# A change to a kernel

A Trainium2 kernel in raw Bass. Each change is traced through the code before it is run; then its result is given, and at the end why.

## The kernel

This version passes the check below. Parts that the changes do not touch are left out, as marked.

~~~python
from contextlib import ExitStack
import numpy as np
import concourse.bass as bass
from concourse import mybir
F32 = mybir.dt.float32
F32R = mybir.dt.float32r
BF16 = mybir.dt.bfloat16
ALU = mybir.AluOpType
ACT = mybir.ActivationFunctionType
AX_X = mybir.AxisListType.X
P = 128
SEQS, SEQ, D = 16, 256, 128
# ... lines 13 to 36 left out
class Event:
# ... lines 38 to 42 left out
    def at(self, s, i=None):
        done = s * self.per_step + (self.per_step if i is None else i + 1)
        return self.sem, done * self.unit
# ... lines 46 to 56 left out
    def wait_ge(self, sem, value):
        if value > self.met.get(sem, 0):
            self.met[sem] = value
            self.engine.wait_ge(sem, value)
def two_layers(nc, A, out):
    pe, act, dve, pool, sp = nc.tensor, nc.scalar, nc.vector, nc.gpsimd, nc.sync
    with ExitStack() as ctx:
# ... lines 64 to 67 left out
        def event(name, per_step=1, unit=1):
            return Event(semaphore(name), per_step, unit)
# ... lines 70 to 110 left out
        half_power = sb("half_power", [P, 2, TILES])
# ... lines 112 to 116 left out
        mv = sb("mv", [P, 2, TILES, 2])
        ve = sb("ve", [P, 2, 2, TILES])
        rstd = sb("rstd", [P, 2, 2, TILES])
        shift = sb("shift", [P, 2, 2, TILES])
# ... lines 121 to 127 left out
        mr0 = sb("mr0", [P, TILES, E0])
        wr0 = sb("wr0", [P, E0, TILES])
        wt0 = sb("wt0", [E0, TOK])
        qka = sb("qka", [P, 2, TOK])
        qks = sb("qks", [P, 2, TOK])
        rtmp = sb("rtmp", [P, 2, TOK])
        qr = sb("qr", [P, PAIRS, TOK])
        kr = sb("kr", [P, PAIRS, TOK])
        vr = sb("vr", [P, TILES, HEADS, DH])
        nmax = sb("nmax", [P, 3, 4])
        pw = sb("pw", [P, 2, 4, SEQ])
        pt = sb("pt", [P, 2, 8, P])
        den = sb("den", [P, 3, 4])
        rden = sb("rden", [P, TILES, HEADS])
        atc = sb("atc", [P, 4, TOK])
        hid = pw[:, :, :, :].rearrange("p r (a b) k -> p (r a) (b k)", b=2)
        z0r = y1r
        lay = pt[:, 1, 4:8, :].rearrange("p a q -> p (a q)")
        wden = pt[0:HEADS, 0, 4:8, :].rearrange("p a q -> p (a q)")
        acc0 = lay
        out0 = [[(y0r if s else x1s)[:, :, :].rearrange("p t d -> p (t d)"),
                 pt[:, 0, 4:8, :].rearrange("p a q -> p (a q)")] for s in range(STEPS)]
        def rows_of(ap):
            return ap.rearrange("p (t d) -> p t d", d=D)
        z1r = orow = rows_of(wide[:, 3, :])
        er1 = sb("er1", [P, TILES * E1])
        sc1 = sb("sc1", [P, TILES, E1])
        ch1 = sb("ch1", [P, TILES, E1])
        top = sb("top", [P, TILES * GROUPS, 8])
        gs1 = sb("gs1", [P, TILES, GROUPS])
        gt1, eq1 = (er1[:, h * 64:(h + 1) * 64].rearrange("p (t e f) -> p t e f", e=GROUPS, f=GROUPS)
                    for h in range(2))
        rk1 = sb("rk1", [P, TILES * GROUPS])
        gm1 = sb("gm1", [P, TILES * GROUPS])
        mk1 = sb("mk1", [P, TILES, E1])
        mr1 = sb("mr1", [P, TILES, E1])
        sm1 = sb("sm1", [P, TILES])
        wr1 = sb("wr1", [P, TILES, E1])
        wt1 = sb("wt1", [E1, TOK])
        def half_pt(r):
            return pt[:, r, 0:4, :].rearrange("p a q -> p (a q)")
        ut = [[wide[:, 3, :], atc[:, 3, :]] if s else [half_pt(0), half_pt(1)] for s in range(STEPS)]
        kk = [(pw[:, 0, :, :] if s else qks[:, :, :].rearrange("p a (b k) -> p (a b) k", k=SEQ)).rearrange(
            "p (g j) k -> p g j k", g=G) for s in range(STEPS)]
        qa1, qs1 = qka, qks
        vrow = [rtmp[:, g, :].rearrange("p (b e) -> p b e", e=GE) for g in range(G)]
        gu = sb("gu", [P, 2, TOK])
        y1f = [pw[:, 1, 2:4, :].rearrange("p a k -> p (a k)") if s else gu[:, 0, :] for s in range(STEPS)]
        bs = gu[:, 1, :]
        sgl = wide[:, 0:3, :]
        hh = [atc[:, n, :] for n in range(3)] + [
            pt[:, n // 2, 4 * (n % 2):4 * (n % 2) + 4, :].rearrange("p a q -> p (a q)") for n in range(3)]
        ps = ctx.enter_context(nc.psum_tensor("ps", [P, 8, 512], F32))
        scratch0 = nc.dram_tensor("scratch0", (E0, TOK), F32).ap()
        scratch2 = nc.dram_tensor("scratch2", (HEADS, TOK), F32).ap()
        scratch1 = nc.dram_tensor("scratch1", (E1, TOK), F32).ap()
        def bank(k):
            return ps[:, k, :]
        SCORE_RING = (2, 3, 4, 5, 6)
        VALUE_BANK = 1
        TURN_BANKS = (0, 7)
        UPS0 = (4, 5)
        UPS1 = (0, 1, 4, 5)
        ACC = 7
        DOWNS0 = (0, 1)
        def score_bank(u, par):
            return SCORE_RING[(2 * u + par) % 5]
        def affine(s, i):
            return qa1[:, i, :] if s else bank((6, 2)[i])
        def columns0(s):
            return yc[0 if s == 0 else 1]
        def columns1(s):
            return yc[1 if s == LAST else 0]
        LOADED = {n: semaphore("w_" + n) for n in weights}
        X = [event("x_even", 1, 16), event("x_odd", 1, 16)]
        OUT = event("out", 1, 16)
        SCRATCH0, SCRATCH1, SCRATCH2 = (event(n, 1, 16) for n in ("scratch0", "scratch1", "scratch2"))
        DEN_WIDE = event("den_wide", 2, 16)
        WB = [semaphore(f"wb{k}") for k in range(RING)]
        STAGED = [semaphore(f"staged{k}") for k in range(2)]
# ... lines 208 to 213 stand in the diff
            "y0_turned", "z0_turned", "y1_turned", "z1_turned"))
        Y0_HIGH, Y0_LOW, Y1_COLS, Y1_HIGH, Y1_LOW = (event(n) for n in (
            "y0_high", "y0_low", "y1_cols", "y1_high", "y1_low"))
        Z0_HIGH, Z0_COLS, Z0_LOW, Z1_HIGH, Z1_COLS, Z1_LOW = (event(n) for n in (
            "z0_high", "z0_cols", "z0_low", "z1_high", "z1_cols", "z1_low"))
        WQK_SPLIT, WV_SPLIT, UVW_SPLIT = event("wqk_split"), event("wv_split"), event("uvw_split")
        PROJECTED, SWAPPED, STRAIGHT, TURNED_K, TURNED_Q, ROPED_K, ROPED = (event(n, PAIRS) for n in (
            "projected", "swapped", "straight", "turned_k", "turned_q", "roped_k", "roped"))
        VALUES, VALUE_ROWS = event("values", TILES), event("value_rows", TILES)
        SCORES, MAXIMA, INVERTED, WEIGHED, OUT_COLS = (event(n, UNITS) for n in (
            "scores", "maxima", "inverted", "weighed", "out_cols"))
        EXPS, TRANSPOSED, PT = (event(n, 2 * UNITS) for n in ("exps", "transposed", "pt"))
        DEN_TURNED, DEN_COPIED, NORMALISED = event("den_turned"), event("den_copied"), event("normalised", PAIRS)
        LOGITS0, LOGITS0_ROWS, LOGITS0_LESS, EXP0, WEIGHTS0, WEIGHTS0_TURNED, WT0 = (event(n) for n in (
            "logits0", "logits0_rows", "logits0_less", "exp0", "weights0", "weights0_turned", "wt0"))
        UP0, GELU, DOWN0 = (event(n, 2 * (E0 + 1)) for n in ("up0", "gelu", "down0"))
        WEIGHTED0, ADDED0 = event("weighted0", E0), event("added0", E0 - 2)
        ATTENTION_OUT, JOINED0 = event("attention_out"), event("joined0")
        LAY0, ROWS0, X1, X1S = event("lay0"), event("rows0"), event("x1"), event("x1s")
        LOGITS1, TANH1, WEIGHTS1, WEIGHTS1_TURNED, WT1 = (
            event(n) for n in ("logits1", "tanh1", "weights1", "weights1_turned", "wt1"))
        UV, UV_SILU, AFFINE, SWAPPED1, TURNED1, ROPED1 = (event(n, k) for n, k in (
            ("uv", 3), ("uv_silu", 3), ("affine", 2), ("swapped1", 2), ("turned1", 2), ("roped1", 2)))
        V1, V1_BIASED, V1_SILU, QK1, KERNEL1, KV1, GATED = (event(n, 2) for n in (
            "v1", "v1_biased", "v1_silu", "qk1", "kernel1", "kv1", "gated"))
        GATE, SILU, UP, HH_WEIGHED, DOWN = (event(n, CH1 + 1) for n in (
            "gate", "silu", "up", "hh_weighed", "down"))
        HH_POOL, HH_DVE = event("hh_pool", CH1 - 2), event("hh_dve", 2)
        GATED_OUT, LAY1, ROWS1, OUT_ROWS = event("gated_out"), event("lay1"), event("rows1"), event("out_rows")
        HIGH, LOW = event("high"), event("low", 13)
        DVE_OWN, POOL_OWN = Chain(semaphore("dve_own")), Chain(semaphore("pool_own"))
        def wb_layer0(k, s):
            return WB[k], 16 * (s + 1) + 64 * max(0, s - 1)
        def wb_layer1(n, s):
            return WB[n % RING], 16 * min(s + 2, STEPS) + 64 * s + 32 * (n // RING + 1)
        def hh_event(s, c):
            if c < 0:
                return HH_WEIGHED.at(s, 0)
            return HH_POOL.at(s, c) if c < CH1 - 2 else HH_DVE.at(s, c - (CH1 - 2))
        def spread(ap, dims):
            return bass.AP(tensor=ap.tensor, offset=ap.offset, ap=[list(ap.ap[0])] + [list(d) for d in dims])
        def seqs(ap):
            return ap.rearrange("p (g t) -> p g t", g=G)
        def table(rope, i):
            return spread(rope[:, i, :], [(0, G), (1, SEQ)])
        first_loads = ["cols", "wqk", "wv", "rope0", "rw0", "gw", "w1"]
        load_order = first_loads + [n for n in weights if n not in first_loads]
        def load(engine, name):
            t, src = weights[name]
            engine.dma_start(t[tuple(slice(None) for _ in t.shape)], src).then_inc(LOADED[name], 16)
        staged = [("sgu", 0)] + [(n, c) for n in ("eg", "eu") for c in range(0, CH1, 4)]
        SPLIT_RW0, SPLIT_W1, SPLIT_STAGED = 0, 1, 4
        def staging(n):
            name, c = staged[n]
            chunks = 2 if name == "sgu" else 4
            half = gu[:, n % 2, :].rearrange("p (c k) -> p c k", k=P)[:, 0:chunks, :]
            src = A["sgu"] if name == "sgu" else A[name][:, c:c + 4, :]
            parts = [sgu[:, part, :, :] if name == "sgu" else {"eg": eg, "eu": eu}[name][:, part, c:c + 4, :]
                     for part in range(2)]
            return half, src, parts
        def sp_program():
            w = Waits(sp)
            sp.dma_start(xin[:, 0, :, :], A["x"][0]).then_inc(*X[0].one)
            for n, name in enumerate(load_order):
                if n % 2 == 0:
                    load(sp, name)
            sp.dma_start(xin[:, 1, :, :], A["x"][1]).then_inc(*X[1].one)
            def stage(n):
                if n >= 2:
                    w.wait_ge(*LOW.at(0, SPLIT_STAGED + n - 2))
                half, src, _ = staging(n)
                sp.dma_start(half, src).then_inc(STAGED[n % 2], 16)
            def weights_layer0_out(s):
                if s:
                    w.wait_ge(*WEIGHTS0.at(s))
                else:
                    w.wait_ge(*WT0.at(s))
                for k in range(RING):
                    w.wait_ge(*(wb_layer0(k, 0) if s == 1 else wb_layer1(RING + k, s - 2)) if s else (WB[k], 0))
                if s:
# ... lines 294 to 378 left out
        def pe_program():
# ... lines 380 to 384 left out
            def turn_rows(src, k, done, emptied):
# ... lines 386 to 388 left out
                m.then_inc(*done.one)
# ... lines 390 to 841 left out
        def act_program():
# ... lines 843 to 846 left out
            def copy(dst, src, done):
                act.activation(dst, src, ACT.Copy).then_inc(*done.one)
            def affine_cols(k, g, b, high, done):
                w.wait_ge(LOADED["cols"], 16)
                for dst, e in ((zc[:, 0, :], high), (bank(k), done)):
                    act.activation(dst, bank(k), ACT.Identity, bias=cols[:, b:b + 1],
                                   scale=cols[:, g:g + 1]).then_inc(*e.one)
            def y0_high(s, k):
                w.wait_ge(*Y0_TURNED.at(s))
                copy(columns0(s)[:, 0, :], bank(k), Y0_HIGH)
            def y1_cols(s, k):
                w.wait_ge(*Y1_TURNED.at(s))
                if s == 0:
                    w.wait_ge(*LOW.at(0, SPLIT_STAGED + len(staged) - 1))
                copy(y1f[s], bank(k), Y1_COLS)
            def y1_high(s):
                w.wait_ge(*Y1_COLS.at(s))
                if s < LAST:
                    w.wait_ge(*UP.at(s - 1))
                copy(columns1(s)[:, 0, :], y1f[s], Y1_HIGH)
            def z0_cols(s, k):
                w.wait_ge(*Z0_TURNED.at(s))
                affine_cols(k, C_LN0G, C_LN0B, Z0_HIGH, Z0_COLS)
            def z1_cols(s, k):
                w.wait_ge(*Z1_TURNED.at(s))
                affine_cols(k, C_LN1G, C_LN1B, Z1_HIGH, Z1_COLS)
            def value_rows(s, t, k):
                w.wait_ge(*VALUES.at(s, t))
                w.wait_ge(*WEIGHED.at(s - 1))
                copy(vr[:, t, :, 0:DH], bank(k).rearrange("p (h d) -> p h d", d=DH), VALUE_ROWS)
            def exps(s, u, par):
                w.wait_ge(*MAXIMA.at(s, u))
                w.wait_ge(*(INVERTED.at(s, u - 3) if u >= 3 else INVERTED.at(s - 1)))
                if u >= 2:
                    w.wait_ge(*TRANSPOSED.at(s, 2 * (u - 2) + par))
                elif s == 1:
                    w.wait_ge(*DOWN0.at(0))
                for qt in range(2):
                    j = 2 * par + qt
                    m = act.activation(
                        pw[:, u % 2, j, :], ps[:, score_bank(u, par), qt * SEQ:(qt + 1) * SEQ], ACT.Exp,
                        bias=nmax[:, u % 3, j:j + 1], scale=1.0, accum_out=den[:, u % 3, j:j + 1])
                m.then_inc(*EXPS.one)
            def out_cols(s, u):
                p, g = u // G, u % G
                w.wait_ge(*WEIGHED.at(s, u))
                if u == UNITS - G and s > 1:
                    w.wait_ge(*GATED.at(s - 1))
                copy(atc[:, p, g * SEQ:(g + 1) * SEQ], bank(VALUE_BANK)[:, 0:SEQ], OUT_COLS)
            def denominators(s, k):
                w.wait_ge(*DEN_TURNED.at(s))
                copy(wden, bank(k)[0:HEADS, :], DEN_COPIED)
            def exp0(s):
                w.wait_ge(*LOGITS0_LESS.at(s))
                act.activation(pr0[:, :, :], lg0[:, :, :], ACT.Exp).then_inc(*EXP0.one)
            def wt0_copy(s, k):
                w.wait_ge(*WEIGHTS0_TURNED.at(s))
                copy(wt0[:, :], bank(k)[0:E0, :], WT0)
            def gelu(s, e):
                for c in range(2):
                    gelu_half(s, e, c)
            def gelu_half(s, e, c):
                n = 2 * place0(e) + c
                w.wait_ge(*UP0.at(s, n))
                if n < 4:
                    w.wait_ge(*TRANSPOSED.at(s, 2 * 6 + n))
                else:
                    w.wait_ge(*DOWN0.at(s, n - 4))
                act.activation(hid[:, n % 4, :], bank(UPS0[n % 2]), ACT.Gelu,
                               bias=cols[:, C_B1 + 2 * e + c:C_B1 + 2 * e + c + 1],
                               scale=1.0).then_inc(*GELU.one)
            def lay1(s):
                w.wait_ge(*DOWN.at(s))
                act.activation(lay[:, :], bank(ACC), ACT.Identity, bias=cols[:, C_OB:C_OB + 1],
                               scale=1.0).then_inc(*LAY1.one)
            def normalise(layer, twice, s, dst, src, done):
                w.wait_ge(*SHIFT[layer].at(s))
                for t in range(TILES):
                    m = act.activation(dst[:, t, :], src[:, t, :], ACT.Identity,
                                       bias=shift[:, layer, twice, t:t + 1],
                                       scale=rstd[:, layer, twice, t:t + 1])
                m.then_inc(*done.one)
            def y0_rows(s):
                if s > 1:
                    w.wait_ge(*ADDED0.at(s - 1))
                normalise(0, 0, s, y0r, xin[:, s % 2, :, :], Y0_ROWS)
            def z0_rows(s):
# ... lines 934 to 940 stand in the diff
            def y1_rows(s):
                normalise(1, 0, s, y1r, x1, Y1_ROWS)
            def z1_rows(s):
                w.wait_ge(*NORMALISED.at(s))
                normalise(1, 1, s, z1r, x1, Z1_ROWS)
            def tanh1(s, k):
                w.wait_ge(*LOGITS1.at(s))
                act.activation(er1[:, :], bank(k)[:, 0:TILES * E1], ACT.Tanh, scale=0.5).then_inc(*TANH1.one)
            def wt1_copy(s, k):
                w.wait_ge(*WEIGHTS1_TURNED.at(s))
                w.wait_ge(*SCRATCH1.at(s - 1))
                copy(wt1[:, :], bank(k)[0:E1, :], WT1)
            def uv_silu(s, c, i, dst, k):
                w.wait_ge(*UV.at(s, i))
                if s == 0 and c == 2:
                    w.wait_ge(*LOW.at(0, SPLIT_STAGED + len(staged) - 1))
                elif s == 0:
                    w.wait_ge(*WEIGHED.at(1, 6 + c))
                act.activation(dst, bank(k), ACT.Silu, bias=cols[:, C_UVB + c:C_UVB + c + 1],
                               scale=1.0).then_inc(*UV_SILU.one)
            def affine1(s):
                w.wait_ge(*UV_SILU.at(s, 0))
                w.wait_ge(*QK1.at(s - 1))
                if s == 0:
                    w.wait_ge(*V1_BIASED.at(0))
                for i in range(2):
                    act.activation(affine(s, i), bs[:, :], ACT.Identity, bias=cols[:, C_BETA + i:C_BETA + i + 1],
                                   scale=cols[:, C_GAMMA + i:C_GAMMA + i + 1]).then_inc(*AFFINE.one)
            def v1_silu(s, h):
                w.wait_ge(*V1_BIASED.at(s, h))
                act.activation(vrow[h][:, :, :], vrow[h][:, :, :], ACT.Silu).then_inc(*V1_SILU.one)
            def silu(s, c):
                w.wait_ge(*GATE.at(s, c + 1))
                if c >= 2:
                    w.wait_ge(*hh_event(s, c - 3))
                else:
                    if s < LAST:
                        w.wait_ge(*NORMALISED.at(s + 1))
                    if s:
                        w.wait_ge(*hh_event(s - 1, (14, 15, 13)[c + 1]))
                act.activation(sgl[:, (c + 1) % 3, :], bank(UPS1[2 * ((c + 1) % 2)]), ACT.Silu).then_inc(*SILU.one)
            def attention(s):
                first, second = s == 0, s == 1
                if first or second:
                    exps(s, 0, 0)
                    exps(s, 0, 1)
                for u in range(1, UNITS):
                    exps(s, u, 0)
                    if u > 2 or u == 2 and s < 2:
                        out_cols(s, u - 2)
                    if u == 1 and second:
                        exp0(s)
                    if u == 4 and first:
                        exp0(s)
                    if u == 6 and first:
                        wt0_copy(s, score_bank(5, 1))
                    if u == 5 and second:
                        z1_cols(0, score_bank(4, 1))
                    exps(s, u, 1)
                    if u == 2 and s > 1:
                        out_cols(s, 0)
                    if u == 3 and second:
                        z1_rows(0)
                if second:
                    uv_silu(0, 2, 0, bs[:, :], 3)
                    out_cols(s, 6)
                    uv_silu(0, 0, 1, ut[0][0], 4)
                    v1_silu(0, 0)
                    out_cols(s, 7)
                    denominators(s, 6)
                    uv_silu(0, 1, 2, ut[0][1], 0)
                    v1_silu(0, 1)
                    gelu(s, E0)
                    gelu_half(s, 0, 0)
                else:
                    gelu_half(s, E0, 0)
                    out_cols(s, 6)
                    gelu_half(s, E0, 1)
                    gelu_half(s, 0, 0)
                    out_cols(s, 7)
# ... lines 1021 to 1130 left out
        def dve_program():
# ... lines 1132 to 1135 left out
            def variance(layer, src):
# ... lines 1137 to 1139 left out
                for t in range(TILES):
                    m = dve.bn_aggr(mv[:, layer, t, :], stats[:, layer, t, :])
                own(m)
                dve.tensor_scalar(ve[:, layer, 0, :], mv[:, layer, :, 1], EPS, None, ALU.add)
                dve.tensor_scalar(ve[:, layer, 1, :], mv[:, layer, :, 1], 1.0 + EPS, EPS * EPS,
                                  ALU.mult, ALU.add).then_inc(*VARIANCE[layer].one)
# ... lines 1146 to 1151 left out
            def shifts(layer, s):
                w.wait_ge(*RSTD[layer].at(s))
                mean = mv[:, layer, :, 0]
                dve.scalar_tensor_tensor(
                    out=shift[:, layer, :, :], in0=spread(mean, [(0, 2), (2, TILES)]), scalar=-1.0,
                    in1=rstd[:, layer, :, :], op0=ALU.mult, op1=ALU.mult).then_inc(*SHIFT[layer].one)
# ... lines 1158 to 1176 left out
            def rope_in(s, p, k):
# ... lines 1178 to 1183 left out
                dve.tensor_tensor(seqs(rtmp[:, h, :]), seqs(bank(k)), table(rope0, 0), ALU.mult)
                dve.tensor_tensor(seqs(bank(k) if s else qka[:, h, :]), seqs(bank(k)), table(rope0, 2),
                                  ALU.mult).then_inc(*STRAIGHT.one)
# ... lines 1187 to 1220 left out
            def rank(gt, eq, rk, value, n):
# ... lines 1222 to 1225 left out
                own(dve.tensor_tensor(eq[:, :, :, :], eq[:, :, :, :],
                                      spread(tri[:, :, :], [(0, TILES), (E0, n), (1, n)]), ALU.mult))
# ... lines 1228 to 1249 left out
            def route0_weights(s):
# ... lines 1251 to 1254 left out
                own(dve.tensor_tensor(pr0[:, :, :], pr0[:, :, :], spread(mx0[:, :], [(1, TILES), (0, E0)]),
                                      ALU.mult))
                dve.scalar_tensor_tensor(
                    out=wr0[:, :, :].rearrange("p e t -> p t e"), in0=mr0[:, :, :], scalar=TAKEN, in1=pr0[:, :, :],
                    op0=ALU.is_equal, op1=ALU.mult).then_inc(*WEIGHTS0.one)
            def weigh0(s, e):
# ... lines 1261 to 1271 left out
                dve.scalar_tensor_tensor(
                    out=out0[s][e % 2] if e else acc0, in0=bank(DOWNS0[e % 2]), scalar=cols[:, C_B2 + e:C_B2 + e + 1],
                    in1=wb[:, e, :], op0=ALU.add, op1=ALU.mult).then_inc(*WEIGHTED0.one)
# ... lines 1275 to 1297 left out
            def route1_scores(s):
                w.wait_ge(LOADED["gb"], 16)
                w.wait_ge(*TANH1.at(s))
                own(dve.tensor_scalar(sc1[:, :, :].rearrange("p t e -> p (t e)"), er1[:, :], 0.5, 0.5,
                                      ALU.mult, ALU.add))
# ... lines 1303 to 1310 left out
            def route1_mask(s):
# ... lines 1312 to 1314 left out
                own(dve.tensor_tensor(mk, flat, spread(gm1[:, :], [(1, TILES * GROUPS), (0, E1 // GROUPS)]),
                                      ALU.mult))
# ... lines 1317 to 1324 left out
            def route1_weights(s):
                own(dve.tensor_tensor(mr1[:, :, :], mr1[:, :, :], mk1[:, :, :], ALU.not_equal))
                own(dve.tensor_tensor(mr1[:, :, :], mr1[:, :, :], sc1[:, :, :], ALU.mult))
# ... lines 1328 to 1330 left out
                dve.scalar_tensor_tensor(
                    out=wr1[:, :, :], in0=mr1[:, :, :], scalar=2.5,
                    in1=spread(sm1[:, :], [(1, TILES), (0, E1)]), op0=ALU.mult,
                    op1=ALU.mult).then_inc(*WEIGHTS1.one)
# ... lines 1335 to 1343 left out
            def rope1_add(s, i):
                w.wait_ge(LOADED["rope1"], 16)
                own(dve.tensor_tensor(seqs(affine(s, i)), seqs(affine(s, i)), table(rope1, 0), ALU.mult))
# ... lines 1347 to 1351 left out
            def kernel1(s, g, k):
                w.wait_ge(LOADED["relb"], 16)
                w.wait_ge(*QK1.at(s, g))
                own(dve.scalar_tensor_tensor(
                    out=kk[s][:, g, :, :], in0=bank(k).rearrange("p (j i) -> p j i", i=SEQ),
                    scalar=float(D) ** -0.5, in1=flipped, op0=ALU.mult, op1=ALU.add))
                dve.scalar_tensor_tensor(
                    out=kk[s][:, g, :, :], in0=kk[s][:, g, :, :], scalar=0.0, in1=kk[s][:, g, :, :],
                    op0=ALU.max, op1=ALU.mult).then_inc(*KERNEL1.one)
            def gate1(s, g, k):
# ... lines 1362 to 1366 left out
                for ec in range(2):
                    m = dve.tensor_tensor(
                        gu[:, ec, g * SEQ:(g + 1) * SEQ], bank(k)[:, ec * SEQ:(ec + 1) * SEQ],
                        ut[s][ec][:, g * SEQ:(g + 1) * SEQ], ALU.mult)
                m.then_inc(*GATED.one)
            def weighted(s, c):
                h, k = (c + 1) % len(hh), UPS1[2 * ((c + 1) % 2) + 1]
                w.wait_ge(*UP.at(s, c + 1))
                if c < 0:
                    w.wait_ge(*DOWN.at(s - 1))
                    w.wait_ge(*SILU.at(s, 0))
                    dve.tensor_tensor(hh[h], bank(k), sgl[:, 0, :], ALU.mult).then_inc(*HH_WEIGHED.one)
# ... lines 1379 to 1382 left out
                dve.tensor_tensor(hh[h], bank(k), wb[:, c % (2 * RING), :], ALU.mult).then_inc(*HH_WEIGHED.one)
                if c >= CH1 - 2:
                    w.wait_ge(*SILU.at(s, c + 1))
                    w.wait_ge(*HH_WEIGHED.at(s, c + 1))
                    dve.tensor_tensor(hh[h], hh[h], sgl[:, (c + 1) % 3, :], ALU.mult).then_inc(*HH_DVE.one)
            def split_high(high, whole):
                dve.tensor_copy(high, whole).then_inc(*HIGH.one)
            def attention(s):
# ... lines 1391 to 1397 left out
                for u in range(UNITS):
# ... lines 1399 to 1408 left out
                    if u == 2 and second:
                        shifts(1, 0)
# ... lines 1411 to 1427 left out
                if first:
                    shifts(0, 1)
# ... lines 1430 to 1470 left out
            def experts0_and_chain1(s):
# ... lines 1472 to 1474 left out
                shifts(0, n)
# ... lines 1476 to 1483 left out
                weigh0(s, 2)
                route1_groups(x)
                gate1(x, 0, 3)
                gate1(x, 1, 2)
                route1_mask(x)
                z0_low(n, 6)
                weigh0(s, 3)
                rope_in(n, 0, 6)
                route1_top(x)
                weigh0(s, 4)
                rope_in(n, 1, 2)
                rope_out(n, 0, 6)
                route1_weights(x)
                rope_out(n, 1, 2)
                weigh0(s, 5)
                rope_in(n, 2, 6)
                weigh0(s, 6)
                rope_in(n, 3, 2)
                rope_out(n, 2, 6)
                join0(s)
                weigh0(s, 7)
                lay0(s)
                rope_out(n, 3, 2)
            def experts1(s):
                x, n, more = s - 1, s + 1, s < LAST
                weighted(x, -1)
                x1_rows(s, 6)
                weighted(x, 0)
                variance1(s)
                weighted(x, 1)
                if more:
                    y0_low(n, 3)
                weighted(x, 2)
                shifts(1, s)
                weighted(x, 3)
                z1_low(s, 6)
                weighted(x, 4)
                if more:
                    route0_logits(n, 2)
                if s + 2 < STEPS:
                    variance0(s + 2)
                weighted(x, 5)
                weighted(x, 6)
                if s + 2 < STEPS:
                    shifts(0, s + 2)
                swap1(s, 0)
                swap1(s, 1)
                weighted(x, 7)
                v1_bias(s, 0, 6)
                rope1_add(s, 0)
                weighted(x, 8)
                v1_bias(s, 1, 3)
                rope1_add(s, 1)
                weighted(x, 9)
                route1_scores(s)
                weighted(x, 10)
                kernel1(s, 0, 6)
                kernel1(s, 1, 2)
                route1_groups(s)
                weighted(x, 11)
                if more:
                    route0_top(n)
                    route0_less(n)
                else:
                    route1_mask(s)
                weighted(x, 12)
                gate1(s, 0, 3)
                gate1(s, 1, 6)
                if not more:
                    route1_top(s)
                weighted(x, 13)
                if not more:
                    route1_weights(s)
                weighted(x, 14)
                if more:
                    maxima(n, 0)
                weighted(x, 15)
                y1_low(s)
                if more:
                    maxima(n, 1)
# ... lines 1564 to 1571 stand in the diff
            rope_out(0, 0, 2)
            rope_in(0, 1, 3)
            dve.wait_ge(LOADED["rw0"], 16)
            split_high(rw0[:, 0, :], rw0_whole[:, :])
            rope_in(0, 2, 0)
            for s in range(STEPS):
                attention(s)
                if s == 1:
                    experts0_and_chain1(s)
                else:
                    experts0(s)
                if s:
                    experts1(s)
            out_rows(LAST - 1, 1)
            for c in range(-1, CH1):
                weighted(LAST, c)
            out_rows(LAST, 4)
        def pool_program():
            w = Waits(pool)
            def own(instruction):
                instruction.then_inc(*POOL_OWN.one())
                w.wait_ge(*POOL_OWN.last())
            def constants():
                own(pool.memset(ident[:, :], 0.0))
                pool.affine_select(out=ident[:, :], in_=ident[:, :], compare_op=ALU.not_equal, fill=1.0,
                                   base=0, pattern=[[-1, P]], channel_multiplier=1).then_inc(*IDENT.one)
                pool.memset(half_power[:, :, :], -0.5)
                own(pool.memset(mask[:, :, :], 0.0))
                for qt, sign in enumerate((1, -1)):
                    m = pool.affine_select(out=mask[:, qt, :], in_=mask[:, qt, :], compare_op=ALU.is_ge,
                                           fill=MASKED, base=0, pattern=[[-sign, P]],
                                           channel_multiplier=sign)
                m.then_inc(*CONSTANTS.one)
            def power(layer, s):
                w.wait_ge(*VARIANCE[layer].at(s))
                pool.tensor_tensor(rstd[:, layer, :, :], ve[:, layer, :, :], half_power[:, :, :],
                                   ALU.pow).then_inc(*RSTD[layer].one)
            def rope_turn(s, p):
                h = p % 2
                w.wait_ge(LOADED["rope0"], 16)
                w.wait_ge(*SWAPPED.at(s, p))
                w.wait_ge(*SCORES.at(s - 1))
                pool.tensor_tensor(seqs(kr[:, p, :]), seqs(qks[:, h, :]), table(rope0, 1),
                                   ALU.mult).then_inc(*TURNED_K.one)
                pool.tensor_tensor(seqs(qr[:, p, :]), seqs(qks[:, h, :]), table(rope0, 3),
                                   ALU.mult).then_inc(*TURNED_Q.one)
            def normalise(s, p):
                w.wait_ge(*DEN_WIDE.at(s))
                w.wait_ge(*OUT_COLS.at(s))
                pool.tensor_tensor(atc[:, p, :], atc[:, p, :], wide[:, p, :], ALU.mult).then_inc(*NORMALISED.one)
            def add0(s, e):
                w.wait_ge(*WEIGHTED0.at(s, e))
                if e > 1:
                    w.wait_ge(*ADDED0.at(s, e - 2))
                pool.tensor_tensor(acc0, acc0, out0[s][e % 2], ALU.add).then_inc(*ADDED0.one)
            def gate_hidden(s, c):
                h = (c + 1) % len(hh)
                w.wait_ge(*HH_WEIGHED.at(s, c + 1))
                w.wait_ge(*SILU.at(s, c + 1))
                pool.tensor_tensor(hh[h], hh[h], sgl[:, (c + 1) % 3, :], ALU.mult).then_inc(*HH_POOL.one)
            def rope1_turn(s, i):
                w.wait_ge(LOADED["rope1"], 16)
                w.wait_ge(*SWAPPED1.at(s, i))
                pool.tensor_tensor(seqs(qs1[:, i, :]), seqs(qs1[:, i, :]), table(rope1, 1),
                                   ALU.mult).then_inc(*TURNED1.one)
            def shortcut(s):
                w.wait_ge(*Y1_ROWS.at(s))
                w.wait_ge(*OUT_ROWS.at(s - 1))
                pool.tensor_tensor(x1s[:, :, :], x1[:, :, :], y1r[:, :, :], ALU.add).then_inc(*X1S.one)
            def rope_add_k(s, p):
                w.wait_ge(*STRAIGHT.at(s, p))
                w.wait_ge(*ROPED_K.at(s, p - 1))
                w.wait_ge(*TURNED_K.at(s, p))
                pool.tensor_tensor(kr[:, p, :], kr[:, p, :], rtmp[:, p % 2, :], ALU.add).then_inc(*ROPED_K.one)
            def rope_add_q(s, p):
                w.wait_ge(*ROPED.at(s, p - 1))
                w.wait_ge(*TURNED_Q.at(s, p))
                pool.tensor_tensor(qr[:, p, :], qr[:, p, :], qka[:, p % 2, :], ALU.add).then_inc(*ROPED.one)
            def split_low(low, whole, high):
                pool.tensor_tensor(low, whole, high.bitcast(F32), ALU.subtract).then_inc(*LOW.one)
# ... lines 1652 to 1672 left out
            def attention(s):
                if s == 0:
# ... lines 1675 to 1685 left out
                    power(0, 1)
                    for n in range(3, 5):
                        split_staged(n)
                if s == 1:
                    power(1, 0)
                    for n in range(5, len(staged)):
                        split_staged(n)
                    power(0, 2)
            def experts0(s):
                n, more = s + 1, s < LAST
                if s == 0:
                    rope_turn(n, 0)
                    add0(s, 1)
                    rope_turn(n, 1)
                    normalise(s, 0)
                    add0(s, 2)
                    rope_turn(n, 2)
                    normalise(s, 1)
                    add0(s, 3)
                    rope_turn(n, 3)
                    normalise(s, 2)
                    add0(s, 4)
                    normalise(s, 3)
                    add0(s, 5)
                    add0(s, 6)
                    return
                if more:
                    rope_turn(n, 0)
                normalise(s, 0)
                if more:
                    rope_turn(n, 1)
                add0(s, 1)
                normalise(s, 1)
                if more:
                    rope_turn(n, 2)
                add0(s, 2)
                normalise(s, 2)
                if more:
                    rope_turn(n, 3)
                add0(s, 3)
                normalise(s, 3)
                add0(s, 4)
                add0(s, 5)
                add0(s, 6)
            def experts0_and_chain1(s):
                x, n = s - 1, s + 1
                rope1_turn(x, 0)
                rope1_turn(x, 1)
                normalise(s, 0)
                shortcut(x)
                normalise(s, 1)
                add0(s, 1)
                add0(s, 2)
                normalise(s, 2)
                add0(s, 3)
                normalise(s, 3)
                rope_turn(n, 0)
                add0(s, 4)
                rope_add_k(n, 0)
                rope_turn(n, 1)
                rope_add_k(n, 1)
                add0(s, 5)
                rope_turn(n, 2)
                rope_add_k(n, 2)
                add0(s, 6)
                rope_turn(n, 3)
                rope_add_k(n, 3)
            def experts1(s):
                x = s - 1
                gate_hidden(x, 0)
                power(1, s)
                for c in range(1, 6):
                    gate_hidden(x, c)
                if s + 2 < STEPS:
                    power(0, s + 2)
                gate_hidden(x, 6)
                rope1_turn(s, 0)
                gate_hidden(x, 7)
                rope1_turn(s, 1)
                for c in range(8, CH1 - 2):
                    gate_hidden(x, c)
                if s < LAST:
                    shortcut(s)
            constants()
            power(0, 0)
            split_wv()
            rope_turn(0, 0)
            rope_turn(0, 1)
            w.wait_ge(*HIGH.at(0))
            split_low(rw0[:, 1, :], rw0_whole[:, :], rw0[:, 0, :])
            for s in range(STEPS):
                attention(s)
                if s == 1:
                    experts0_and_chain1(s)
                else:
                    experts0(s)
                if s:
                    experts1(s)
            shortcut(LAST)
            for c in range(CH1 - 2):
                gate_hidden(LAST, c)
        sp_program()
        act_program()
        pool_program()
        dve_program()
        pe_program()
def shape_constants():
    f4 = np.float32
    half = np.arange(0, DH, 2).astype(np.float64)
    inv = (1.0 / 10000.0 ** (half / DH)).astype(f4).astype(np.float64)
    base = (half + 0.4 * DH) / (1.4 * DH)
    tok = np.arange(SEQ, dtype=np.float64)
    rope0 = np.zeros((P, 4, SEQ), f4)
    for part, (shift, sign, gain) in enumerate(((WINDOW, -1.0, 1.0), (2 * WINDOW, 1.0, DH ** -0.5))):
        pos = tok + shift - WINDOW
        ang = np.outer(inv, pos)
        sc = base[:, None] ** (sign * (pos - 3 * WINDOW // 2) / (WINDOW // 2)) * gain
        for head in range(2):
            rows = slice(64 * head, 64 * head + 64)
            rope0[rows, 2 * part, :] = np.repeat(np.cos(ang) * sc, 2, axis=0)
            s = np.repeat(np.sin(ang) * sc, 2, axis=0)
            s[0::2] *= -1.0
            rope0[rows, 2 * part + 1, :] = s
    freq = np.power(10000.0, (np.arange(D // 2, dtype=f4) / f4(D // 2)).astype(np.float64)).astype(f4)
    ang = (freq[:, None] * tok.astype(f4)[None, :]).astype(f4).astype(np.float64)
    rope1 = np.zeros((P, 2, SEQ), f4)
    rope1[:, 0] = np.repeat(np.cos(ang), 2, axis=0)
    s = np.repeat(np.sin(ang), 2, axis=0)
    s[0::2] *= -1.0
    rope1[:, 1] = s
    tri = np.tril(np.ones((E0, E0), f4), -1)
    return {"rope0": rope0, "rope1": rope1, "tri": tri}
def lay_out(i):
    def t(a):
        return np.asarray(a)
    rows = lambda a: t(a).reshape(STEPS, TILES, P, D).transpose(0, 2, 1, 3)
    wqkv = t(i["L0_attn_w_qkv"])
    wqk = wqkv[:HEADS * DH].reshape(HEADS, 2, DH // 2, D).transpose(3, 0, 2, 1).reshape(D, HEADS * DH)
    pair = lambda a: a.reshape(2, D // 2).transpose(1, 0).reshape(D)
    uvw, uvb = t(i["L1_attn_uv_w"]), t(i["L1_attn_uv_b"])
    base_w = uvw[2 * GE:].reshape(2, D // 2, D).transpose(1, 0, 2).reshape(D, D)
    b2 = np.concatenate([t(i["L0_ffn_rb2"]), t(i["L0_ffn_sb2"])[None]])
    b1 = np.concatenate([t(i["L0_ffn_rb1"]), t(i["L0_ffn_sb1"])[None]]).reshape(2 * (E0 + 1), P)
    cols = np.stack([t(i["L0_attn_ln_g"]), t(i["L0_attn_ln_b"]), *b1,
                     uvb[0:P], uvb[P:2 * P], pair(uvb[2 * GE:]),
                     pair(t(i["L1_attn_gamma"])[0]), pair(t(i["L1_attn_gamma"])[1]),
                     pair(t(i["L1_attn_beta"])[0]), pair(t(i["L1_attn_beta"])[1]),
                     t(i["L1_attn_o_b"]), t(i["L1_attn_ln_w"]), t(i["L1_attn_ln_b"]), *b2], axis=1)
    w = t(i["L1_attn_w"])
    wext = np.concatenate([np.repeat(w[:1], 65), w, w, np.repeat(w[-1:], 192 + 1)])
    two = lambda a: t(a).reshape(CH1, 2 * HID1, D).transpose(2, 0, 1)
    return {
        "x": rows(i["L0_attn_x"]),
        "cols": cols,
        "wqk": wqk,
        "wv": wqkv[HEADS * DH:].T,
        "rw0": t(i["L0_ffn_router_w"]),
        "rb0": t(i["L0_ffn_router_b"]),
        "wo0": t(i["L0_attn_w_out"]).T.reshape(4, P, D).transpose(1, 0, 2),
        "w1": np.concatenate([t(i["L0_ffn_rw1"]), t(i["L0_ffn_sw1"])[None]]).transpose(1, 0, 2),
        "w2": np.concatenate([t(i["L0_ffn_rw2"]), t(i["L0_ffn_sw2"])[None]])
                .reshape(E0 + 1, 2, P, D).transpose(2, 0, 1, 3),
        "gw": t(i["L1_ffn_gate_w"]).T,
        "gb": t(i["L1_ffn_gate_bias"]),
        "uvw": np.concatenate([uvw[0:GE], base_w, uvw[GE:2 * GE]]).T,
        "vb": uvb[GE:2 * GE],
        "wo1": t(i["L1_attn_o_w"]).T.reshape(2, P, D).transpose(1, 0, 2),
        "sgu": np.stack([t(i["L1_ffn_shared_gate"]).T, t(i["L1_ffn_shared_up"]).T], axis=1),
# ... lines 1854 to 1872 left out
~~~

## The check

Each version is built for the chip and then run in the instruction-level simulator with its race detector on. The run must end, and the outputs must be finite and agree with the reference within bounds. A version can fail by a data race, a semaphore race, a deadlock, NaN or inf, wrong values, a read of memory that it has not written, or a refusal by the build. The simulator fills memory that was never written with NaN and refuses most reads of bytes that still belong to an earlier tile.

## Change 1, to the kernel above

~~~diff
--- before.py
+++ after.py
@@ -208,6 +208,7 @@
         CONSTANTS, IDENT, SHORT_IDENT = event("constants"), event("ident"), event("short_ident")
         VARIANCE, RSTD = [event("variance0"), event("variance1")], [event("rstd0"), event("rstd1")]
         SHIFT = [event("shift0"), event("shift1")]
+        FIRST_RSTD, FIRST_SHIFT = event("first_rstd"), event("first_shift")
         Z0_TILE = event("z0_tile", TILES)
         Y0_ROWS, Z0_ROWS, Y1_ROWS, Z1_ROWS = (event(n) for n in ("y0_rows", "z0_rows", "y1_rows", "z1_rows"))
         Y0_TURNED, Z0_TURNED, Y1_TURNED, Z1_TURNED = (event(n) for n in (
@@ -934,7 +935,7 @@
                 w.wait_ge(*X1S.at(s - 2))
                 normalise(0, 1, s, z0r, xin[:, s % 2, :, :], Z0_ROWS)
             def first_z0_rows():
-                w.wait_ge(*SHIFT[0].at(0))
+                w.wait_ge(*FIRST_SHIFT.at(0))
                 for t in range(TILES):
                     act.activation(z0r[:, t, :], xin[:, 0, t, :], ACT.Identity, bias=shift[:, 0, 1, t:t + 1],
                                    scale=rstd[:, 0, 1, t:t + 1]).then_inc(*Z0_TILE.one)
@@ -1564,8 +1565,12 @@
                     route0_weights(n)
             dve.wait_ge(*CONSTANTS.at(0))
             variance0(0)
-            shifts(0, 0)
             split_wqk()
+            for twice, ready, done in ((1, FIRST_RSTD, FIRST_SHIFT), (0, RSTD[0], SHIFT[0])):
+                w.wait_ge(*ready.at(0))
+                dve.scalar_tensor_tensor(
+                    out=shift[:, 0, twice, :], in0=mv[:, 0, :, 0], scalar=-1.0, in1=rstd[:, 0, twice, :],
+                    op0=ALU.mult, op1=ALU.mult).then_inc(*done.one)
             z0_low(0, 6)
             rope_in(0, 0, 2)
             y0_low(0, 7)
~~~

### Trace

1. The diff, in order.
   - Hunk 1 creates two semaphores through `event("first_rstd")` and `event("first_shift")`, each with `per_step` 1 and `unit` 1.
   - Hunk 2 makes ScalarE's `first_z0_rows` wait on `FIRST_SHIFT.at(0)` instead of `SHIFT[0].at(0)`. It still reads `shift[:, 0, 1, t]` and `rstd[:, 0, 1, t]`.
   - Hunk 3 removes `shifts(0, 0)` from the VectorE prologue. After `split_wqk()` it adds a two-trip loop that waits on `FIRST_RSTD` and then `RSTD[0]`, writes `shift[:, 0, 1, :]` and then `shift[:, 0, 0, :]`, and increments `FIRST_SHIFT` and then `SHIFT[0]`.

2. Hunk 1, semaphore budget. Do two more semaphores exceed the 256 on the core, of which some are reserved? The printed event lists make about 103 semaphores from `CONSTANTS` to `POOL_OWN`. The X, OUT, scratch, wide and staging ones add nine, besides the ring and one per weight. The ring and weight sizes are not printed, but `wb_layer1` and `lay_out` suggest a few tens. The total stays below the limit.

3. Hunk 2, the values read. Does the second trip variable match the slice? With `twice = 1`, the first trip writes `shift[:, 0, 1, :]`, which is what `bias=shift[:, 0, 1, t:t + 1]` reads. The increment on that instruction is `FIRST_SHIFT.one`, and the wait is for `done = 0 * 1 + 1 = 1`, times unit 1. This side pairs one increment with a threshold of 1. ScalarE's `rstd[:, 0, 1, t]` read is covered only if the VectorE instruction itself waited for the power result, so the producer of `FIRST_RSTD` matters next.

4. Hunk 3, operands. The output `shift[:, 0, twice, :]`, `mv[:, 0, :, 0]` and `rstd[:, 0, twice, :]` are each [P, TILES]. All lie in SBUF as full-partition tensors starting at partition 0, so both tensor inputs start in the same quadrant. The input `mv[:, 0, :, 0]` steps by 2, as the old `spread(mean, [(0, 2), (2, TILES)])` did. The formula, mean times -1 times rstd, is unchanged, so shape and arithmetic close.

5. Hunk 3, trip one, the wait. The tuple is `(1, FIRST_RSTD, FIRST_SHIFT)`, and `w.wait_ge(*ready.at(0))` asks for `first_rstd >= 1`. `Waits.wait_ge` emits the wait when `value > self.met.get(sem, 0)`. The semaphore is new, so nothing was recorded as met: 1 > 0, and the wait is emitted rather than elided.

6. Who increments `first_rstd`? The rstd producer is GpSimd's `power`, which writes all of `rstd[:, layer, :, :]` and ends in `ALU.pow).then_inc(*RSTD[layer].one)`. The prologue call `power(0, 0)` therefore raises `RSTD[0]` to 1 and leaves `FIRST_RSTD` alone. Could an omitted line do it? The name is first created by this diff, and the earlier version had no such name. Any use would have to be an added line. The diff's only uses are the definition and the loop tuple, and neither increments it. `POOL_OWN`, `IDENT` and `CONSTANTS` are other semaphores. The value stays 0.

7. Could the loop serve the other entry first? The order is literal, `(1, ...)` before `(0, ...)`, and VectorE has one instruction stream. Its second wait, on `RSTD[0].at(0)`, is satisfiable but stands behind the first. VectorE stops after `split_wqk()`.

8. What depends on the stopped stream? `FIRST_SHIFT` and `SHIFT[0]` stay at 0 for step 0. ScalarE's `first_z0_rows` waits on the former, and `normalise(0, 0, 0, ...)` in `y0_rows(0)` waits on `SHIFT[0].at(0)`. `Z0_TILE` and `Y0_ROWS` are then not produced. On VectorE itself, `z0_low(0, 6)`, `rope_in(0, 0, 2)` and every `attention(s)` lie behind the wait. `STRAIGHT` is not raised either, so GpSimd's `rope_add_k` and `rope_add_q` would stall as well. No path feeds back to raise `first_rstd`.

9. Remaining place: moving `split_wqk()` ahead of the shifts. Its body is left out, so its own waits cannot be checked. It could only stop VectorE earlier, not release the later wait. The later calls `shifts(0, 1)`, `shifts(0, n)` and `shifts(0, s + 2)` keep raising `SHIFT[0]` once per step, so its counts would stay aligned if reached.

10. Weighing. The slices, shapes and `FIRST_SHIFT` pairing hold. The unmatched wait on `FIRST_RSTD` does not: it needs 1 and no instruction supplies it, on every schedule. It blocks VectorE in the prologue, before any output could be wrong or any reordered read could race. The forecast is a hang, with VectorE waiting forever on `first_rstd` and the other engines stalling behind it.

Verdict before the run: it deadlocks (chance of passing: 2 in 100).

### Result

The version deadlocked.

~~~text
DeadlockException: Deadlock detected!
simulate(): machine quiescent with 27 timeline(s) still parked — deadlock:
  core 0 I-2508: parked on SemWait { wait: SyncWait { sync_type: semaphore, id: 167, ant_name: Some("s_swapped"), wait_mode: sem_ge_imm, wait_value: Some(1), wait_reg: None }, receive_overhead_ns: 35 }
  core 0 I-3317: parked on SemWait { wait: SyncWait { sync_type: semaphore, id: 141, ant_name: Some("s_first_rstd"), wait_mode: sem_ge_imm, wait_value: Some(1), wait_reg: None }, receive_overhead_ns: 7 }
  core 0 I-519: parked on SemWait { wait: SyncWait { sync_type: semaphore, id: 142, ant_name: Some("s_first_shift"), wait_mode: sem_ge_imm, wait_value: Some(1), wait_reg: None }, receive_overhead_ns: 8 }
[cut]
~~~

## Trying a fix

Step 6 found it: I-3317 waits for `s_first_rstd` to reach 1, and I-519 waits for `s_first_shift` behind it. The repair supplies `FIRST_RSTD` from GpSimd: split the prologue's `power(0, 0)` by `twice`, keeping the early half. The message is cut.

~~~diff
--- before.py
+++ after.py
@@ -1773,5 +1773,8 @@
                     shortcut(s)
             constants()
-            power(0, 0)
+            w.wait_ge(*VARIANCE[0].at(0))
+            for twice, done in ((1, FIRST_RSTD), (0, RSTD[0])):
+                pool.tensor_tensor(rstd[:, 0, twice, :], ve[:, 0, twice, :], half_power[:, twice, :],
+                                   ALU.pow).then_inc(*done.one)
             split_wv()
             rope_turn(0, 0)
~~~

Each VectorE trip now has one increment, attached to the power that writes its half, in the order of the waits. `RSTD[0]` still rises once for step 0, so later counts hold. Both halves of `ve` are covered by the `VARIANCE[0]` wait. The parked wait shows that VectorE got past `split_wqk()`. The remaining risk is a race in left-out readers of step 0's `shift` or `rstd`, which appears small. Chance of passing: 93 in 100.

The patched version passed the check.

The passing run confirms that both prologue waits are met and that no race shows in this order; it was not made on a chip. The patch cures the fault and keeps the early half of the change. It adds no wait beyond the one on `VARIANCE[0]` that `power(0, 0)` already made. Moving `split_wqk()` ahead of the loop was not tested alone.

## Why change 1 failed

A wait for 1 on a semaphore that nothing increments never ends; this follows from the code. Before the change `shifts(0, 0)` waited on `RSTD[0]`, which `power(0, 0)` raised after writing both halves. The Trainium skill's page on debugging hangs lists unsatisfiable semaphore waits as a cause of hangs, so a chip would hang too (not run).

The trace in hindsight. The cause matches: step 6 decided it, and steps 5 and 7 added that the wait is emitted and comes first. Recounted, the printed list from `CONSTANTS` to `POOL_OWN` makes 105 semaphores with the two new ones and 103 without them, and the X, output, scratch, wide and staging ones make nine, as step 2 says. That step's "a few tens" for the remainder was an estimate, and the build reaching simulation settles that the total fits. Step 6 inferred that left-out lines hold no increment, which the parked wait supports. Step 9 left the body of `split_wqk()` open; the parked wait shows that it does not keep VectorE from reaching the loop, and the patched version passed with it in its new place.

To carry over. When a change splits one completion event into two, find for each new semaphore the instruction that increments it, on the producer's engine as well as the consumer's. A producer left unsplit still signals only the old event.
